# A change to a kernel

A Trainium2 kernel in Tile. Each change is traced through the code before it is run; then its result is given, and at the end why.

## The inputs

From the reference program:

~~~python
kernel_name = 'mk_gnn_resnorm_d2_gnn_r8_f751b6'
~~~

The reference program's inputs, by name, type and shape:

~~~text
x: float32 [6250, 128]
src: int32 [200000]
dst: int32 [200000]
edge_attr_128: float32 [200000, 128]
L0_gnn_Wq: float32 [8, 128, 16]
L0_gnn_Wk: float32 [8, 128, 16]
L0_gnn_Wv: float32 [8, 128, 16]
L0_gnn_Wke: float32 [8, 128, 16]
L0_gnn_Wve: float32 [8, 128, 16]
L0_gnn_gq: float32 [8, 16]
L0_gnn_bq: float32 [8, 16]
L0_gnn_gk: float32 [8, 16]
L0_gnn_bk: float32 [8, 16]
L0_gnn_gv: float32 [8, 16]
L0_gnn_bv: float32 [8, 16]
L0_gnn_gke: float32 [8, 16]
L0_gnn_bke: float32 [8, 16]
L0_gnn_gve: float32 [8, 16]
L0_gnn_bve: float32 [8, 16]
L0_gnn_relk_W: float32 [32, 16]
L0_gnn_relk_b: float32 [16]
L0_gnn_relk_g: float32 [16]
L0_gnn_relk_beta: float32 [16]
L0_gnn_relv_W: float32 [32, 16]
L0_gnn_relv_b: float32 [16]
L0_gnn_relv_g: float32 [16]
L0_gnn_relv_beta: float32 [16]
L0_gnn_z_W: float32 [16, 16]
L0_gnn_z_b: float32 [16]
L0_gnn_z_g: float32 [16]
L0_gnn_z_beta: float32 [16]
L1_gnn_W1: float32 [128, 128]
L1_gnn_b1: float32 [128]
L1_gnn_W2: float32 [128, 128]
L1_gnn_b2: float32 [128]
L1_gnn_W3: float32 [128, 128]
L1_gnn_b3: float32 [128]
~~~

## The kernel

This version passes the check below. Parts that the changes do not touch are left out, as marked.

~~~python
from contextlib import ExitStack
import numpy as np
import concourse.bass as bass
import concourse.tile as tile
from concourse import mybir
from concourse.bass import ds
FT = mybir.dt.float32
BF = mybir.dt.bfloat16
F16 = mybir.dt.float16
I32 = mybir.dt.int32
AF = mybir.ActivationFunctionType
OP = mybir.AluOpType
AX = mybir.AxisListType
PSUM = bass.MemoryType.PSUM
DRAM = bass.MemoryType.DRAM
N, E, H = 6250, 200000, 8
NTL = 49
NP = NTL * 128
NR = 6400
G, T = 56, 28
GE = G and T * 128
EP = G * GE
# ... lines 23 to 27 left out
class Gnn:
    def __init__(self, ctx, tc, et, xt, x, srcg, dstg, dstr, dstj, dstf, ds0, dge, srcf, wt, vec, blk, rows, wl, cst, out):
        self.ctx, self.tc, self.nc = ctx, tc, tc.nc
        self.et, self.xt, self.x, self.srcg, self.dstg = et, xt, x, srcg, dstg
        self.dstr, self.dstj, self.dstf, self.srcf = dstr, dstj, dstf, srcf
        self.ds0, self.dge = ds0, dge
        self.wt, self.vec, self.blk, self.rows, self.wl, self.cst, self.out = wt, vec, blk, rows, wl, cst, out
        self.run()
    def dram(self, name, shape, dt):
        return self.dpool.tile(shape, dt, name=name)
    def run(self):
        ctx, tc, nc = self.ctx, self.tc, self.nc
        self.dpool = ctx.enter_context(tc.tile_pool(name="dram", bufs=1, space=DRAM))
        self.cp = ctx.enter_context(tc.tile_pool(name="cp", bufs=1))
        self.TAB = self.dram("TAB", [NP, 240], FT)
        self.Q3 = self.dram("Q3", [NR, 384], BF)
        self.AGG = self.dram("AGG", [NR, 128], FT)
        self.NID = self.dram("NID", [NP, 1], I32)
# ... lines 46 to 53 stand in the diff
                self.fp = c.enter_context(tc.tile_pool(name="fastc", bufs=1))
                self.fast_l0()
                self.build_a()
                self.fast_l1()
        with cmp.Else():
            with ExitStack() as c:
                self.sp = c.enter_context(tc.tile_pool(name="slowc", bufs=1))
                self.slow_l0()
                self.slow_l1()
    def consts(self):
        nc, cp = self.nc, self.cp
        cst = cp.tile([128, 376], FT, name="cst")
        nc.sync.dma_start(cst, self.cst)
        self.HB, self.PM, self.ident = cst[:, 0:120], cst[:, 120:248], cst[:, 248:376]
        self.bm8 = cp.tile([128, 8], FT, name="bm8")
        nc.vector.tensor_reduce(self.bm8, cst[:, 248:376].rearrange("p (h d) -> p h d", d=16), axis=AX.X, op=OP.add)
        self.vc = cp.tile([128, len(VEC)], FT, name="vc")
        nc.scalar.dma_start(self.vc, self.vec)
        self.eps = cp.tile([128, 1], FT, name="eps")
        nc.vector.memset(self.eps, EPS)
        self.pidx_i = cp.tile([128, 1], I32, name="pidx_i")
        nc.gpsimd.iota(self.pidx_i, pattern=[[0, 1]], base=0, channel_multiplier=1)
        self.pidx = cp.tile([128, 1], FT, name="pidx")
        nc.vector.tensor_copy(self.pidx, self.pidx_i)
        ii = cp.tile([128, 128], I32, name="iota_i")
        nc.gpsimd.iota(ii, pattern=[[1, 128]], base=0, channel_multiplier=0)
        self.iota = cp.tile([128, 128], FT, name="iota")
        nc.vector.tensor_copy(self.iota, ii)
        self.iob = cp.tile([128, 128], BF, name="iob")
        nc.vector.tensor_copy(self.iob, ii)
        self.identb = cp.tile([128, 128], BF, name="identb")
        nc.vector.tensor_copy(self.identb, self.ident)
        nd = self.nd = cp.tile([128, NR // 128], I32, name="nd")
        nc.gpsimd.iota(nd, pattern=[[128, NR // 128]], base=0, channel_multiplier=1)
        nc.sync.dma_start(self.NID.rearrange("(i p) o -> p (i o)", p=128), nd[:, :NTL])
    def exp_ln_table(self):
        nc = self.nc
        i = mybir.InstLoadActFuncSet(name=nc.get_next_instruction_name(), act_func_set_id=6,
                                     engine=mybir.EngineType.Activation)
        nc.scalar.add_instruction(i)
    def col(self, n):
        return self.vc[:, VI[n]:VI[n] + 1]
    def weights(self):
# ... lines 97 to 105 stand in the diff
        self.w123 = cp.tile([128, 3, 128], FT, name="w123")
        nc.sync.dma_start(self.w123, self.wl)
        with tc.tile_pool(name="wp", bufs=1) as wp, tc.tile_pool(name="wps", bufs=2, space=PSUM) as ps:
            wt = wp.tile([128, 5, 128], FT, name="wt_sb")
            nc.sync.dma_start(wt, self.wt)
            blk = wp.tile([128, 5, 128], FT, name="blk_sb")
            nc.scalar.dma_start(blk, self.blk)
            WQ, WK, WV, WKE, WVE = range(5)
            HB, PM = self.HB, self.PM
# ... lines 115 to 120 left out
            mmw(WKE, HB, 120, self.ewu[:, 0:120])
            mmw(WVE, HB, 120, self.ewu[:, 120:240])
            mmw(WQ, HB, 120, self.nwu[:, 0:120])
            mmw(WK, HB, 120, self.nwu[:, 120:240])
            mmw(WV, HB, 120, self.nwu[:, 240:360])
# ... lines 126 to 130 left out
            for yi, g, wi, dst in ((0, "gke", WKE, self.ewt[:, 0:120]), (2, "gve", WVE, self.ewt[:, 120:240]),
                                   (1, "gk", WK, self.nwt[:, 128:248]), (3, "gv", WV, self.nwt[:, 248:368])):
# ... lines 133 to 140 left out
            mmw(WQ, m, 128, self.nwt[:, 0:128])
            def bc(n):
                return self.col(n).to_broadcast([128, 128])
            p = ps.tile([128, 512], FT, name="wpp")
            nc.tensor.matmul(p[:, 0:128], bc("bq"), mq, start=True, stop=True)
            for o, b1, y1, b2, y2, b3 in ((128, "bk", 1, "bke", 0, "kb"), (248, "bv", 3, "bve", 2, "vb")):
                nc.tensor.matmul(p[:, o:o + 120], bc(b1), y[:, y1, :], start=True, stop=False)
                nc.tensor.matmul(p[:, o:o + 120], bc(b2), y[:, y2, :], start=False, stop=False)
                nc.tensor.matmul(p[:, o:o + 120], bc(b3), HB, start=False, stop=True)
            nc.vector.tensor_copy(self.nct, p[:, :368])
# ... lines 151 to 154 left out
    def rsq(self, out, in_, tmp):
        nc = self.nc
        nc.scalar.activation(tmp, in_, AF.Ln, bias=self.eps, scale=1.0 / 16)
        nc.scalar.activation(out, tmp, AF.Exp, scale=-0.5)
    def nodes(self):
        tc, nc = self.tc, self.nc
        B = 7
        with tc.tile_pool(name="np", bufs=2) as wk, tc.tile_pool(name="nps", bufs=2, space=PSUM) as ps:
            zt = wk.tile([128, 384], BF, name="zt")
            nc.vector.memset(zt, 0.0)
            nc.sync.dma_start(self.Q3[NP:NR, :], zt)
            for b in range(NTL // B):
                xb = wk.tile([128, B * 128], FT, name="xb")
                nc.sync.dma_start(xb, self.xt[:, b * B * 128:(b + 1) * B * 128])
                sq = wk.tile([128, B, 360], FT, name="sq")
                for i in range(B):
                    pu = ps.tile([128, 512], FT, name="pu")
                    nc.tensor.matmul(pu[:, :360], xb[:, i * 128:(i + 1) * 128], self.nwu, start=True, stop=True)
                    nc.scalar.activation(sq[:, i, :], pu[:, :360], AF.Square)
                var = wk.tile([128, B * 24], FT, name="var")
                nc.vector.tensor_reduce(var, sq.rearrange("p b (h d) -> p (b h) d", d=15), axis=AX.X, op=OP.add)
                r = wk.tile([128, B, 24], FT, name="r")
                lt = wk.tile([128, B * 24], FT, name="lt")
                self.rsq(r.rearrange("p b h -> p (b h)"), var, lt)
                res = wk.tile([128, B, 368], FT, name="res")
                for i in range(B):
                    pt = ps.tile([128, 512], FT, name="pt")
                    nc.tensor.matmul(pt[:, :368], xb[:, i * 128:(i + 1) * 128], self.nwt, start=True, stop=True)
                    nc.vector.tensor_mul(res[:, i, 0:120].rearrange("p (h d) -> p h d", d=15),
                                         pt[:, 0:120].rearrange("p (h d) -> p h d", d=15),
                                         r[:, i, 0:8].unsqueeze(2).to_broadcast([128, 8, 15]))
                    nc.vector.tensor_mul(res[:, i, 120:128], pt[:, 120:128], r[:, i, 0:8])
                    nc.vector.tensor_mul(res[:, i, 128:368].rearrange("p (h d) -> p h d", d=15),
                                         pt[:, 128:368].rearrange("p (h d) -> p h d", d=15),
                                         r[:, i, 8:24].unsqueeze(2).to_broadcast([128, 16, 15]))
                nc.vector.tensor_add(res, res, self.nct.unsqueeze(1).to_broadcast([128, B, 368]))
                q3 = wk.tile([128, B, 3, 128], BF, name="q3")
                self.split3(wk, [q3[:, :, k, :] for k in range(3)], res[:, :, 0:128], [128, B, 128])
                rows = slice(b * B * 128, (b + 1) * B * 128)
                nc.sync.dma_start(self.TAB[rows, :].rearrange("(b p) f -> p b f", p=128), res[:, :, 128:368])
                nc.sync.dma_start(self.Q3[rows, :].rearrange("(b p) f -> p b f", p=128),
                                  q3.rearrange("p b k f -> p b (k f)"))
# ... lines 197 to 203 left out
    def index(self):
        tc, nc, cp = self.tc, self.nc, self.cp
        NC = NR // 128
        self.OFF = self.dram("OFF", [NR + 128], FT)
        self.OD = self.dram("OD", [NR, 2], FT)
        self.DREL = self.dram("DREL", [G, GE], BF)
        self.bgi = cp.tile([128, G], I32, name="bgi")
        with tc.tile_pool(name="ip", bufs=1) as wk, tc.tile_pool(name="ipr", bufs=3) as wr, \
                tc.tile_pool(name="ips", bufs=1, space=PSUM) as ps:
# ... lines 213 to 229 left out
            jbi = wk.tile([128, NC], I32, name="jbi")
# ... lines 231 to 234 left out
            nc.vector.tensor_scalar(jb, cnt, -1.0, 0.0, op0=OP.add, op1=OP.max)
# ... lines 236 to 238 left out
            for i in range(NC):
                rw = wr.tile([128, 448], I32, name="rw")
                nc.gpsimd.indirect_dma_start(out=rw, out_offset=None, in_=d448,
                                             in_offset=bass.IndirectOffsetOnAxis(ap=jbi[:, i:i + 1], axis=0))
# ... lines 243 to 245 left out
            nc.vector.scalar_tensor_tensor(cnt, jb, 448.0, cnt2, op0=OP.mult, op1=OP.add)
            pT = ps.tile([NC, 128], FT, name="ipT")
            nc.tensor.transpose(pT, cnt, self.ident)
            od = wk.tile([NC, 128, 2], FT, name="od")
            offT = wk.tile([NC, 128], FT, name="offT")
            nc.vector.tensor_copy(offT, pT)
            nc.vector.tensor_copy(od[:, :, 0], pT)
            tail = wk.tile([1, 128], FT, name="tail")
            nc.vector.memset(tail, float(EP))
            nc.sync.dma_start(self.OFF[0:NR].rearrange("(a b) -> a b", b=128), offT)
            nc.sync.dma_start(self.OFF[NR:NR + 128].rearrange("(a b) -> a b", b=128), tail)
            nxt = wk.tile([NC, 128], FT, name="nxt")
            nc.sync.dma_start(nxt, self.OFF[1:NR + 1].rearrange("(a b) -> a b", b=128))
            nc.vector.tensor_sub(od[:, :, 1], nxt, offT)
            dg = wk.tile([NC, 128], FT, name="dgT")
            nc.vector.tensor_copy(dg, od[:, :, 1])
            nc.sync.dma_start(self.DEG.rearrange("(a b) o -> a (b o)", b=128), dg)
            nc.sync.dma_start(self.OD.rearrange("(a b) o -> a (b o)", b=128), od.rearrange("a b o -> a (b o)"))
            dj = wk.tile([G, GE], I32, name="dj")
            nc.scalar.dma_start(dj, self.dstj)
            dr = wk.tile([G, GE], BF, name="drb")
# ... lines 267 to 269 left out
            nc.scalar.dma_start(self.DREL, dr)
            W = EP // 128
            da = wk.tile([128, W], I32, name="da")
            db = wk.tile([128, W], I32, name="db")
            dc = wk.tile([128, W], I32, name="dc")
# ... lines 275 to 280 left out
            nc.vector.tensor_reduce(v[:, 0:1], jf, axis=AX.X, op=OP.max)
            nc.vector.tensor_tensor(jf, da, dc, op=OP.is_equal)
            nc.vector.scalar_tensor_tensor(jg, da, float(N), jf, op0=OP.is_lt, op1=OP.mult)
            nc.vector.tensor_reduce(v[:, 1:2], jg, axis=AX.X, op=OP.max)
            sp = wk.tile([128, G], FT, name="sp")
            nc.vector.tensor_sub(sp, dgf[:, 1, :], dgf[:, 0, :])
            nc.vector.tensor_scalar(sp, sp, -127.0, None, op0=OP.add)
            nc.vector.tensor_reduce(v[:, 2:3], sp, axis=AX.X, op=OP.max)
            nc.vector.tensor_reduce(v[:, 3:4], v[:, 0:3], axis=AX.X, op=OP.max)
            pv = ps.tile([1, 128], FT, name="ipv")
            nc.tensor.transpose(pv, v[:, 3:4], self.ident)
            vm = wk.tile([1, 1], FT, name="vm")
            nc.vector.tensor_reduce(vm, pv, axis=AX.X, op=OP.max)
            nc.vector.tensor_scalar(vm, vm, 0.0, None, op0=OP.is_le)
            fl = cp.tile([1, 1], I32, name="fl")
            nc.vector.tensor_copy(fl, vm)
        return nc.values_load(fl[0:1, 0:1], min_val=0, max_val=1, skip_runtime_bounds_check_because="a comparison's result")
# ... lines 298 to 394 stand in the diff
                nc.gpsimd.indirect_dma_start(out=run, out_offset=None, in_=QF[:, :],
# ... lines 396 to 411 stand in the diff
                nc.vector.tensor_copy(l3[:, 0, :], se)
# ... lines 413 to 455 stand in the diff
        self.A = [self.dram(f"A{c}", [128, NTL, w], F16) for c, (_, w) in enumerate(self.CH)]
        NB = 25
        PAIRS = NP // 2
        with tc.tile_pool(name="ba", bufs=1) as w1, tc.tile_pool(name="bw", bufs=2) as wk, \
                tc.tile_pool(name="bps", bufs=2, space=PSUM) as ps:
            odp = w1.tile([128, NB, 4], FT, name="odp")
            nc.vector.memset(odp, 0.0)
            ov = self.OD.rearrange("(q two) o -> q (two o)", two=2)
            nc.sync.dma_start(odp[:, :24, :], ov[0:3072, :].rearrange("(k p) o -> p k o", p=128))
            nc.sync.dma_start(odp[:64, 24, :], ov[3072:3136, :])
            oi = w1.tile([128, NB, 2], I32, name="oip")
            nc.vector.tensor_copy(oi, odp[:, :, 0:4:2])
            nidp = w1.tile([128, NB, 2], I32, name="nidp")
            nc.gpsimd.iota(nidp, pattern=[[256, NB], [1, 2]], base=0, channel_multiplier=2)
            nidf = w1.tile([128, NB, 2], FT, name="nidf")
            nc.vector.tensor_copy(nidf, nidp)
            par = w1.tile([128, 2], FT, name="par")
            nc.vector.memset(par[:, 0:1], 0.0)
            nc.vector.memset(par[:, 1:2], 49.0)
            lo2 = w1.tile([128, NB * 128, 2], BF, name="lo2")
            hi2 = w1.tile([128, NB * 128, 2], BF, name="hi2")
            io49 = w1.tile([128, 98], BF, name="io49")
# ... lines 478 to 480 left out
            for k0 in range(0, NB, KB):
                sr = wk.tile([128, KB, 2, 64], I32, name="sr")
                for k in range(KB):
                    for q in range(2):
                        nc.gpsimd.indirect_dma_start(out=sr[:, k, q, :], out_offset=None, in_=sf,
                                                     in_offset=bass.IndirectOffsetOnAxis(ap=oi[:, k0 + k, q:q + 1], axis=0))
                sh = [128, KB, 2, 64]
                dg = odp[:, k0:k0 + KB, 1:4:2].unsqueeze(3).to_broadcast(sh)
                it = self.iota[:, :64].unsqueeze(1).unsqueeze(1).to_broadcast(sh)
                m1 = wk.tile(sh, FT, name="m1")
                m2 = wk.tile(sh, FT, name="m2")
                t1 = wk.tile(sh, FT, name="t1")
                ti = wk.tile(sh, I32, name="ti")
                nc.vector.tensor_tensor(m1, it, dg, op=OP.is_lt)
                nc.vector.tensor_tensor(m2, it, dg, op=OP.is_gt)
                nc.vector.tensor_mul(t1, sr, m1)
                nc.vector.tensor_scalar(m2, m2, 12800.0, None, op0=OP.mult)
                nc.vector.tensor_add(t1, t1, m2)
                nc.vector.tensor_tensor(m2, it, dg, op=OP.is_equal)
                nc.vector.tensor_mul(m2, m2, nidf[:, k0:k0 + KB, :].unsqueeze(3).to_broadcast(sh))
                nc.vector.tensor_add(ti, t1, m2)
                li = wk.tile(sh, I32, name="li")
# ... lines 503 to 506 left out
                nc.vector.tensor_add(m2, m2, par.unsqueeze(1).unsqueeze(3).to_broadcast(sh))
                for k in range(KB):
                    for src, dst in ((m1, lo2), (m2, hi2)):
                        pT = ps.tile([128, 128], FT, name="bT")
                        nc.tensor.transpose(pT, src[:, k].rearrange("p q s -> p (q s)"), self.ident)
                        nc.scalar.copy(dst[:, (k0 + k) * 128:(k0 + k + 1) * 128, :], pT.unsqueeze(2).to_broadcast([128, 128, 2]))
            PB = 10
            for c, (n0, w) in enumerate(self.CH):
                at = wk.tile([128, NTL, 512], F16, name="at")
                p0, np_ = n0 // 2, w // 2
                for b in range(0, np_, PB):
                    n = min(PB, np_ - b)
                    ol = wk.tile([128, PB, 128], BF, name="ol", bufs=3)
                    oh = wk.tile([128, PB, 98], BF, name="oh", bufs=3)
                    for o, io, v, m in ((ol, self.iob, lo2, 64), (oh, io49, hi2, 49)):
                        sh = [128, n, m, 2]
                        nc.vector.tensor_tensor(o[:, :n, :].rearrange("p n (m t) -> p n m t", t=2),
                                                io.rearrange("p (m t) -> p m t", t=2).unsqueeze(1).to_broadcast(sh),
                                                v[:, p0 + b:p0 + b + n, :].unsqueeze(2).to_broadcast(sh), op=OP.is_equal)
# ... lines 526 to 535 left out
    def fast_l1(self):
        tc, nc = self.tc, self.nc
        X1 = self.dram("X1", [128, NP], FT)
        with ExitStack() as cx:
            w1 = cx.enter_context(tc.tile_pool(name="f1", bufs=1))
# ... lines 541 to 551 left out
            with tc.tile_pool(name="fp", bufs=2) as wk, tc.tile_pool(name="fps", bufs=1, space=PSUM) as ps:
# ... lines 553 to 576 left out
            with tc.tile_pool(name="gw", bufs=2) as wk, tc.tile_pool(name="gps", bufs=2, space=PSUM) as ps:
# ... lines 578 to 597 left out
                for l in range(3):
# ... lines 599 to 601 left out
                    for c, (n0, w) in enumerate(self.CH):
# ... lines 603 to 614 left out
                        if l < 2:
                            sq = wk.tile([128, 512], FT, name="sqn")
# ... lines 617 to 636 left out
                            o = wk.tile([128, 4, 128], FT, name="of")
# ... lines 638 to 644 left out
    def ranges(self):
        tc, nc = self.tc, self.nc
        self.LH = self.dram("LH", [2, NTL], I32)
        with tc.tile_pool(name="rp", bufs=1) as wk, tc.tile_pool(name="rps", bufs=1, space=PSUM) as ps:
# ... lines 649 to 688 left out
    def slow_l0(self):
        tc, nc = self.tc, self.nc
        self.QK = self.dram("QK", [G * 128, T * 8], FT)
# ... lines 692 to 698 left out
        et = self.et.rearrange("g f c -> (g f) c")
        with tc.tile_pool(name="s1", bufs=2) as wk, tc.tile_pool(name="s1p", bufs=2, space=PSUM) as ps:
            with tc.For_i(0, G) as g:
                g = self.gid(g)
                eb = wk.tile([128, GE], FT, name="eb")
# ... lines 704 to 707 left out
                qk = wk.tile([128, T, 8], FT, name="qk")
                yn = wk.tile([128, T, 120], FT, name="yn")
                for j in range(T):
# ... lines 711 to 717 left out
                    pu = ps.tile([128, 512], FT, name="pu")
                    nc.tensor.matmul(pu[:, :240], e, self.ewu, start=True, stop=True)
                    nc.tensor.matmul(pu[:, 256:496], e, self.ewt, start=True, stop=True)
                    sq = wk.tile([128, 240], FT, name="sq")
                    nc.scalar.activation(sq, pu[:, :240], AF.Square)
                    v = wk.tile([128, 2, 16], FT, name="v")
                    lt = wk.tile([128, 16], FT, name="lt")
# ... lines 725 to 733 left out
                    lt2 = wk.tile([128, 16], FT, name="lt")
# ... lines 735 to 738 left out
                    pr = wk.tile([128, 120], FT, name="pr")
# ... lines 740 to 749 left out
        with tc.tile_pool(name="s2", bufs=2) as wk, tc.tile_pool(name="s2a", bufs=1) as w1, \
                tc.tile_pool(name="s2p", bufs=1, space=PSUM) as ps:
            with tc.For_i(0, NTL) as i:
                i = self.nid(i)
                lo, hi = self.lohi(lh, i)
                mx = w1.tile([128, 8], FT, name="mx")
# ... lines 756 to 760 left out
                for step in range(2):
                    with tc.For_i(lo, hi) as g:
                        g = self.gid(g)
                        qk = wk.tile([128, T, 8], FT, name="qk")
# ... lines 765 to 769 left out
                        for j in range(T):
# ... lines 771 to 778 left out
                            mk = wk.tile([128, 128], FT, name="mk")
# ... lines 780 to 784 left out
                            else:
# ... lines 786 to 792 left out
                                t1 = wk.tile([128, 1], FT, name="t1")
# ... lines 794 to 801 left out
        with tc.tile_pool(name="s3", bufs=2) as wk:
            with tc.For_i(0, G) as g:
# ... lines 804 to 806 left out
                qk = wk.tile([128, T, 8], FT, name="qk")
# ... lines 808 to 811 left out
                for j in range(T):
                    nc.gpsimd.indirect_dma_start(out=ls[:, j, :], out_offset=None, in_=self.LSE[:, :],
                                                 in_offset=bass.IndirectOffsetOnAxis(ap=ix[:, j:j + 1], axis=0))
# ... lines 815 to 828 left out
    def slow_sum(self, fill, dest, src):
        tc, nc = self.tc, self.nc
        with tc.tile_pool(name="ss", bufs=2) as wk, tc.tile_pool(name="ssa", bufs=1) as w1, \
                tc.tile_pool(name="ssp", bufs=1, space=PSUM) as ps:
            with tc.For_i(0, NTL) as i:
                i = self.nid(i)
                lo, hi = self.lohi(self.lh, i)
                acc = w1.tile([128, 128], FT, name="acc")
# ... lines 837 to 839 left out
                with tc.For_i(lo, hi) as g:
# ... lines 841 to 851 left out
                    oh = wk.tile([128, T, 128], FT, name="oh")
# ... lines 853 to 863 left out
        nc.vector.tensor_reduce(s, xv, axis=AX.X, op=OP.add)
# ... lines 865 to 870 left out
        nc.vector.tensor_reduce(v, q, axis=AX.X, op=OP.add)
# ... lines 872 to 875 left out
    def finish_batch(self, wk, ps, b, out):
        nc, B = self.nc, 7
        rows = slice(b * B * 128, (b + 1) * B * 128)
        ag = wk.tile([128, B, 128], FT, name="ag")
# ... lines 880 to 885 left out
        at = wk.tile([128, B, 128], FT, name="at")
# ... lines 887 to 907 left out
    def slow_l1(self):
        tc, nc, cp = self.tc, self.nc, self.sp
# ... lines 910 to 913 left out
        with tc.tile_pool(name="fp", bufs=2) as wk, tc.tile_pool(name="fps", bufs=1, space=PSUM) as ps:
# ... lines 915 to 917 left out
        AL = self.dram("AL", [NR, 128], FT)
        prev = cp.tile([128, NTL, 128], FT, name="prev")
        brow = cp.tile([128, 3, 128], FT, name="brow")
        nc.sync.dma_start(brow, bass.AP(tensor=self.rows.tensor, offset=3 * 128, ap=[[0, 128], [128, 3], [1, 128]]))
        B = 7
        for l in range(3):
            src = self.x1 if l == 0 else xg
            with tc.tile_pool(name="lp", bufs=2) as wk, tc.tile_pool(name="lps", bufs=2, space=PSUM) as ps:
                for b in range(NTL // B):
# ... lines 927 to 929 left out
                    at = wk.tile([128, B, 128], FT, name="at")
                    nc.scalar.copy(at, pT[:, :B, :])
                    ph = ps.tile([128, 8, 128], FT, name="ph")
                    for i in range(B):
                        nc.tensor.matmul(ph[:, i, :], at[:, i, :], self.w123[:, l, :], start=True, stop=True)
                    hs = wk.tile([128, B, 128], FT, name="hs")
                    nc.vector.tensor_mul(hs, ph[:, :B, :], self.isq[:, b * B:(b + 1) * B].unsqueeze(2).to_broadcast([128, B, 128]))
                    nc.sync.dma_start(HT[b * B * 128:(b + 1) * B * 128, :].rearrange("(b p) f -> p b f", p=128), hs)
            def fill(g, ix, m, wk):
                for j in range(T):
                    nc.gpsimd.indirect_dma_start(out=m[:, j, :], out_offset=None, in_=HT[:, :],
                                                 in_offset=bass.IndirectOffsetOnAxis(ap=ix[:, j:j + 1], axis=0))
            self.slow_sum(fill, AL, True)
            if l == 0:
                xg = cp.tile([128, NTL, 128], FT, name="xg")
            with tc.tile_pool(name="lq", bufs=2) as wk:
                for b in range(NTL // B):
                    rows = slice(b * B * 128, (b + 1) * B * 128)
                    bs = slice(b * B, (b + 1) * B)
# ... lines 949 to 953 left out
                    nc.vector.tensor_mul(a, a, self.isq[:, bs].unsqueeze(2).to_broadcast([128, B, 128]))
                    nc.vector.tensor_add(a, a, brow[:, l:l + 1, :].to_broadcast([128, B, 128]))
                    if l < 2:
                        sq = wk.tile([128, B, 128], FT, name="sq")
                        nc.scalar.activation(sq, a, AF.Square)
                        s = wk.tile([128, B], FT, name="s")
                        nc.vector.tensor_reduce(s, sq, axis=AX.X, op=OP.add)
                        nc.scalar.activation(s, s, AF.Sqrt)
                        nc.vector.tensor_scalar(s, s, 1e-8, None, op0=OP.add)
                        nc.vector.reciprocal(s, s)
                        nc.vector.tensor_mul(a, a, s.unsqueeze(2).to_broadcast([128, B, 128]))
# ... lines 965 to 971 left out
                        for i in range(B):
                            t = b * B + i
                            n = min(128, N - t * 128)
                            nc.sync.dma_start(self.out[t * 128:t * 128 + n, :], o[:n, i, :])
def layout(inp):
    def a(n):
        return np.asarray(inp[n])
    def pad(v, n, fill):
        return np.concatenate([v, np.full((n - v.shape[0],) + v.shape[1:], fill, v.dtype)])
# ... lines 981 to 996 stand in the diff
    r["srcf"] = pad(src, EP + 64, 0)
    hd = [a(L + n).transpose(0, 2, 1).reshape(128, 128) for n in ("Wq", "Wk", "Wv", "Wke", "Wve")]
    r["wt"] = np.ascontiguousarray(np.stack(hd, 1))
    def t8(v):
        return np.tile(v, 8)
    c = [a(L + n).reshape(128) for n in ("gq", "bq", "gk", "bk", "gv", "bv", "gke", "bke", "gve", "bve")]
    c += [t8(a(L + n)) for n in ("relk_g", "relk_b", "relk_beta", "relv_b", "relv_g", "relv_beta")]
    c += [a("L1_gnn_" + n) for n in ("b1", "b2", "b3")]
    r["vec"] = np.ascontiguousarray(np.stack(c, 1))
    def bd(m):
        o = np.zeros((128, 128), m.dtype)
# ... lines 1008 to 1010 left out
    wk, wv = a(L + "relk_W"), a(L + "relv_W")
    r["blk"] = np.ascontiguousarray(np.stack([bd(wk[:16].T), bd(wk[16:].T), bd(wv[:16].T), bd(wv[16:].T), bd(a(L + "z_W"))], 1))
    r["rows"] = np.stack([t8(a(L + "z_b")), t8(a(L + "z_g")), t8(a(L + "z_beta"))] + [a("L1_gnn_" + n) for n in ("b1", "b2", "b3")])
    r["wl"] = np.ascontiguousarray(np.stack([a("L1_gnn_W1"), a("L1_gnn_W2"), a("L1_gnn_W3")], 1))
    hb = np.zeros((16, 15))
    for k in range(1, 16):
        hb[:k, k - 1] = 1.0
        hb[k, k - 1] = -k
        hb[:, k - 1] /= np.sqrt(k * (k + 1.0))
    cst = np.zeros((128, 376), np.float32)
    for h in range(8):
        cst[h * 16:h * 16 + 16, h * 15:h * 15 + 15] = hb
        cst[h * 16:h * 16 + 16, 120 + h * 16:136 + h * 16] = np.eye(16) - 1.0 / 16
    cst[:, 248:376] = np.eye(128)
    r["cst"] = cst
    return r
def kernel(**inputs):
# ... lines 1028 to 1031 left out
    for name, v in layout(inputs).items():
        arrays[f"in_{name}_dram"] = v
        args[name] = nc.dram_tensor(f"in_{name}_dram", v.shape, mybir.dt.from_np(v.dtype), kind="ExternalInput").ap()
    args["out"] = nc.dram_tensor("out_0_dram", (N, 128), FT, kind="ExternalOutput").ap()
# ... lines 1036 to 1039 left out
~~~

## The check

Each version is built for the chip and then run in the instruction-level simulator with its race detector on. The run must end, and the outputs must be finite and agree with the reference within bounds. A version can fail by a data race, a semaphore race, a deadlock, NaN or inf, wrong values, a read of memory that it has not written, or a refusal by the build. The simulator fills memory that was never written with NaN and refuses most reads of bytes that still belong to an earlier tile. Tile gives a tile its slot at its first write; tiles of one tag take their slots in the order in which the code first writes them, while other ready work may be reordered; a deadlock over slots is found when the kernel is built.

## Change 1, to the kernel above

~~~diff
--- before.py
+++ after.py
@@ -46,8 +46,9 @@
         self.DEG = self.dram("DEG", [NR, 1], FT)
         self.exp_ln_table()
         self.consts()
-        self.weights()
-        self.nodes()
+        with tc.tile_pool(name="nwp", bufs=1) as self.nwp:
+            self.weights()
+            self.nodes()
         fast = self.index()
         with tc.If(fast > 0) as cmp:
             with ExitStack() as c:
@@ -97,9 +98,9 @@
         tc, nc, cp = self.tc, self.nc, self.cp
         self.ewu = cp.tile([128, 240], FT, name="ewu")
         self.ewt = cp.tile([128, 240], FT, name="ewt")
-        self.nwu = cp.tile([128, 360], FT, name="nwu")
-        self.nwt = cp.tile([128, 368], FT, name="nwt")
-        self.nct = cp.tile([128, 368], FT, name="nct")
+        self.nwu = self.nwp.tile([128, 360], FT, name="nwu")
+        self.nwt = self.nwp.tile([128, 368], FT, name="nwt")
+        self.nct = self.nwp.tile([128, 368], FT, name="nct")
         self.zm = cp.tile([128, 128], FT, name="zm")
         self.zrows = cp.tile([128, 3, 128], FT, name="zrows")
         nc.sync.dma_start(self.zrows, bass.AP(tensor=self.rows.tensor, offset=0, ap=[[0, 128], [128, 3], [1, 128]]))
@@ -298,97 +299,129 @@
     def fast_l0(self):
         tc, nc = self.tc, self.nc
         HT_ = T // 2
+        PARTS = ((0, 8), (8, 14))
         QF = self.dram("QF", [EP + 128, 8], FT)
         with ExitStack() as c:
             wk = c.enter_context(tc.tile_pool(name="lw", bufs=2))
             w1 = c.enter_context(tc.tile_pool(name="lw1", bufs=1))
             ps = c.enter_context(tc.tile_pool(name="lps", bufs=1, space=PSUM))
-            z = w1.tile([128, 3584], FT, name="mz", tag="eb", bufs=2)
+            z = w1.tile([128, 1920], FT, name="mz", tag="sq", bufs=3)
             nc.gpsimd.memset(z, 0.0)
             q = (EP + 128) * 8 // 128
             qv = QF.rearrange("(p a) b -> p (a b)", p=128)
-            for a in range(0, q, 3584):
-                n = min(3584, q - a)
+            for a in range(0, q, 1920):
+                n = min(1920, q - a)
                 nc.sync.dma_start(qv[:, a:a + n], z[:, :n])
             av = self.AGG.rearrange("(p a) b -> p (a b)", p=128)
-            for a in range(0, NR, 3584):
-                n = min(3584, NR - a)
-                nc.scalar.dma_start(av[:, a:a + n], z[:, :n])
-            sidx = w1.tile([128, G, T], I32, name="sidx")
-            nc.scalar.dma_start(sidx, self.srcg.rearrange("(g p) j -> p g j", p=128))
-            S = {}
-            def stage_a(g):
-                eb = w1.tile([128, GE], FT, name="eb", bufs=2)
-                nc.sync.dma_start(eb, self.et[g])
-                ohT = w1.tile([128, GE], BF, name="ohT", bufs=3)
-                nc.sync.dma_start(ohT, bass.AP(tensor=self.DREL.tensor, offset=self.DREL.offset + g * GE, ap=[[0, 128], [1, GE]]))
-                nc.vector.tensor_scalar(ohT, ohT, self.pidx, None, op0=OP.is_equal)
-                qw = wk.tile([128, 384], BF, name="qw")
+            for a in range(0, NR, 1920):
+                n = min(1920, NR - a)
+                nc.sync.dma_start(av[:, a:a + n], z[:, :n])
+            EB, SI, OH, QW, ODW, Y, R1, R2, QK, SQ, L3, M, ACC = ({} for _ in range(13))
+            def hd(ap):
+                return ap.rearrange("p t (h d) -> p t h d", d=15)
+            def load(h):
+                g, hf = divmod(h, 2)
+                eb = EB[h] = w1.tile([128, HT_ * 128], FT, name="eb", bufs=3)
+                nc.sync.dma_start(eb, self.et[g, :, hf * HT_ * 128:(hf + 1) * HT_ * 128])
+                if hf == 0:
+                    si = SI[g] = w1.tile([128, T], I32, name="si", bufs=3)
+                    nc.sync.dma_start(si, self.srcg[g * 128:(g + 1) * 128, :])
+            def load_g(g):
+                oh = OH[g] = w1.tile([128, GE], BF, name="ohT", bufs=3)
+                nc.sync.dma_start(oh, bass.AP(tensor=self.DREL.tensor, offset=self.DREL.offset + g * GE, ap=[[0, 128], [1, GE]]))
+            def load_win(g):
+                qw = QW[g] = wk.tile([128, 384], BF, name="qw")
                 nc.gpsimd.indirect_dma_start(out=qw, out_offset=None, in_=self.Q3[:, :],
                                              in_offset=bass.IndirectOffsetOnAxis(ap=self.bgi[:, g:g + 1], axis=0))
-                qk = wk.tile([128, T, 8], FT, name="qk")
-                r2v = wk.tile([128, T, 8], FT, name="r2v")
-                ys = []
-                for hf in range(2):
-                    t0 = hf * HT_
-                    sq = wk.tile([128, HT_, 240], FT, name="sq")
-                    for b in range(0, HT_, 2):
-                        pu = ps.tile([128, 2, 240], FT, name="pu", bufs=2)
-                        for k in range(2):
-                            j = t0 + b + k
-                            nc.tensor.matmul(pu[:, k, :], eb[:, j * 128:(j + 1) * 128], self.ewu, start=True, stop=True)
-                        nc.scalar.activation(sq[:, b:b + 2, :], pu, AF.Square)
-                    v = wk.tile([128, HT_ * 16], FT, name="v")
-                    lt = wk.tile([128, HT_ * 16], FT, name="lt")
-                    r1 = wk.tile([128, HT_, 16], FT, name="r1")
-                    nc.vector.tensor_reduce(v, sq.rearrange("p t (h d) -> p (t h) d", d=15), axis=AX.X, op=OP.add)
-                    self.rsq(r1.rearrange("p t h -> p (t h)"), v, lt)
-                    y = w1.tile([128, HT_, 240], FT, name="y", bufs=5)
-                    ys.append(y)
-                    for b in range(0, HT_, 2):
-                        pt = ps.tile([128, 2, 240], FT, name="pt", bufs=2)
-                        for k in range(2):
-                            j = t0 + b + k
-                            nc.tensor.matmul(pt[:, k, :], eb[:, j * 128:(j + 1) * 128], self.ewt, start=True, stop=True)
-                        nc.vector.tensor_mul(y[:, b:b + 2, :].rearrange("p t (h d) -> p (t h) d", d=15),
-                                             pt.rearrange("p t (h d) -> p (t h) d", d=15),
-                                             r1[:, b:b + 2, :].rearrange("p t h -> p (t h)").unsqueeze(2).to_broadcast([128, 32, 15]))
-                        for k in range(2):
-                            nc.gpsimd.indirect_dma_start(
-                                out=y[:, b + k, :], out_offset=None, in_=self.TAB[:, :],
-                                in_offset=bass.IndirectOffsetOnAxis(ap=sidx[:, g, t0 + b + k:t0 + b + k + 1], axis=0),
-                                compute_op=OP.add)
-                    s2 = wk.tile([128, HT_, 240], FT, name="sq")
-                    for b in range(0, HT_, 7):
-                        nc.scalar.activation(s2[:, b:b + 7, :], y[:, b:b + 7, :], AF.Square)
-                    v2 = wk.tile([128, HT_ * 16], FT, name="v")
-                    lt2 = wk.tile([128, HT_ * 16], FT, name="lt")
-                    r2 = wk.tile([128, HT_, 16], FT, name="r1")
-                    nc.vector.tensor_reduce(v2, s2.rearrange("p t (h d) -> p (t h) d", d=15), axis=AX.X, op=OP.add)
-                    self.rsq(r2.rearrange("p t h -> p (t h)"), v2, lt2)
-                    nc.scalar.copy(r2v[:, t0:t0 + HT_, :], r2[:, :, 8:16])
-                    pr = w1.tile([128, HT_, 120], FT, name="pr")
-                    cc = wk.tile([128, HT_, 8], FT, name="cc")
-                    for b in range(0, HT_, 4):
-                        n = min(4, HT_ - b)
-                        pq = ps.tile([128, 4, 128], FT, name="pq")
-                        for k in range(n):
-                            j = t0 + b + k
-                            for m in range(3):
-                                nc.tensor.matmul(pq[:, k, :], ohT[:, j * 128:(j + 1) * 128], qw[:, m * 128:(m + 1) * 128],
-                                                 start=(m == 0), stop=(m == 2))
-                        nc.vector.tensor_mul(pr[:, b:b + n, :], y[:, b:b + n, 0:120], pq[:, :n, 0:120])
-                        nc.scalar.copy(cc[:, b:b + n, :], pq[:, :n, 120:128])
-                    s = wk.tile([128, HT_, 8], FT, name="s")
-                    nc.vector.tensor_reduce(s, pr.rearrange("p t (h d) -> p t h d", d=15), axis=AX.X, op=OP.add)
-                    nc.vector.tensor_mul(s, s, r2[:, :, 0:8])
-                    nc.vector.tensor_add(qk[:, t0:t0 + HT_, :], s, cc)
-                nc.sync.dma_start(QF[g * GE:(g + 1) * GE, :].rearrange("(p j) h -> p (j h)", j=T), qk.rearrange("p j h -> p (j h)"))
-                S[g] = (ohT, ys, qk, r2v)
-            def stage_b(g):
-                od = wk.tile([128, 2], FT, name="odw")
+                od = w1.tile([128, 2], FT, name="odw", bufs=3)
                 nc.gpsimd.indirect_dma_start(out=od, out_offset=None, in_=self.OD[:, :],
                                              in_offset=bass.IndirectOffsetOnAxis(ap=self.bgi[:, g:g + 1], axis=0))
+                ODW[g] = od
+            def onehot(g, a):
+                s = slice(a * GE // 2, (a + 1) * GE // 2)
+                nc.vector.tensor_scalar(OH[g][:, s], OH[g][:, s], self.pidx, None, op0=OP.is_equal)
+            def u_pair(h, b):
+                eb = EB[h]
+                part = 0 if b < 4 else 1
+                if b in (0, 4):
+                    SQ["u", h, part] = w1.tile([128, 8, 240], FT, name="squ", tag="sq", bufs=3)
+                sq = SQ["u", h, part]
+                o = 2 * b - PARTS[part][0]
+                pu = ps.tile([128, 2, 240], FT, name="pu", bufs=2)
+                for k in range(2):
+                    j = 2 * b + k
+                    nc.tensor.matmul(pu[:, k, :], eb[:, j * 128:(j + 1) * 128], self.ewu, start=True, stop=True)
+                nc.scalar.activation(sq[:, o:o + 2, :], pu, AF.Square)
+            def red(kind, h, part, R):
+                t0, t1 = PARTS[part]
+                n = t1 - t0
+                sq = SQ.pop((kind, h, part))
+                if part == 0:
+                    R[h] = w1.tile([128, HT_, 16], FT, name="r" + kind, bufs=2 if kind == "u" else 5)
+                v = wk.tile([128, 128], FT, name="v", bufs=4)
+                nc.vector.tensor_reduce(v[:, :n * 16], sq[:, :n, :].rearrange("p t (h d) -> p (t h) d", d=15), axis=AX.X, op=OP.add)
+                self.rsq(R[h][:, t0:t1, :].rearrange("p t h -> p (t h)"), v[:, :n * 16], v[:, :n * 16])
+            def t_pair(h, b):
+                g, hf = divmod(h, 2)
+                eb = EB[h]
+                if b == 0:
+                    Y[h] = w1.tile([128, HT_, 240], FT, name="y", bufs=5)
+                y = Y[h]
+                pt = ps.tile([128, 2, 240], FT, name="pt", bufs=2)
+                for k in range(2):
+                    j = 2 * b + k
+                    nc.tensor.matmul(pt[:, k, :], eb[:, j * 128:(j + 1) * 128], self.ewt, start=True, stop=True)
+                nc.vector.tensor_mul(y[:, 2 * b:2 * b + 2, :].rearrange("p t (h d) -> p (t h) d", d=15),
+                                     pt.rearrange("p t (h d) -> p (t h) d", d=15),
+                                     R1[h][:, 2 * b:2 * b + 2, :].rearrange("p t h -> p (t h)").unsqueeze(2).to_broadcast([128, 32, 15]))
+                for k in range(2):
+                    j = 2 * b + k
+                    nc.gpsimd.indirect_dma_start(
+                        out=y[:, j, :], out_offset=None, in_=self.TAB[:, :],
+                        in_offset=bass.IndirectOffsetOnAxis(ap=SI[g][:, hf * HT_ + j:hf * HT_ + j + 1], axis=0),
+                        compute_op=OP.add)
+            def y2(h, part, a, n):
+                if a == PARTS[part][0]:
+                    SQ["y", h, part] = w1.tile([128, 8, 240], FT, name="sqy", tag="sq", bufs=3)
+                sq = SQ["y", h, part]
+                o = a - PARTS[part][0]
+                nc.scalar.activation(sq[:, o:o + n, :], Y[h][:, a:a + n, :], AF.Square)
+            def q_quad(h, b):
+                g, hf = divmod(h, 2)
+                t0 = 4 * b
+                n = min(4, HT_ - t0)
+                part = b // 2
+                if b % 2 == 0:
+                    SQ["p", h, part] = w1.tile([128, 8, 120], FT, name="pr", bufs=2)
+                    if b == 0:
+                        SQ["c", h] = wk.tile([128, HT_, 8], FT, name="cc")
+                pr = SQ["p", h, part]
+                o = t0 - PARTS[part][0]
+                pq = ps.tile([128, 4, 128], FT, name="pq", bufs=2)
+                for k in range(n):
+                    j = hf * HT_ + t0 + k
+                    for m in range(3):
+                        nc.tensor.matmul(pq[:, k, :], OH[g][:, j * 128:(j + 1) * 128], QW[g][:, m * 128:(m + 1) * 128],
+                                         start=(m == 0), stop=(m == 2))
+                nc.vector.tensor_mul(pr[:, o:o + n, :], Y[h][:, t0:t0 + n, 0:120], pq[:, :n, 0:120])
+                nc.scalar.copy(SQ["c", h][:, t0:t0 + n, :], pq[:, :n, 120:128])
+            def q_red(h, part):
+                t0, t1 = PARTS[part]
+                pr = SQ.pop(("p", h, part))
+                if part == 0:
+                    SQ["s", h] = wk.tile([128, HT_, 8], FT, name="s")
+                nc.vector.tensor_reduce(SQ["s", h][:, t0:t1, :], hd(pr[:, :t1 - t0, :]), axis=AX.X, op=OP.add)
+            def logits(h):
+                g, hf = divmod(h, 2)
+                s, cc = SQ.pop(("s", h)), SQ.pop(("c", h))
+                if hf == 0:
+                    QK[g] = w1.tile([128, T, 8], FT, name="qk", bufs=4)
+                nc.vector.tensor_mul(s, s, R2[h][:, :, 0:8])
+                nc.vector.tensor_add(QK[g][:, hf * HT_:(hf + 1) * HT_, :], s, cc)
+                nc.sync.dma_start(QF[h * GE // 2:(h + 1) * GE // 2, :].rearrange("(p j) h -> p (j h)", j=HT_),
+                                  QK[g][:, hf * HT_:(hf + 1) * HT_, :].rearrange("p j h -> p (j h)"))
+            def lse_a(g):
+                od = ODW[g]
                 oi = wk.tile([128, 1], I32, name="oi")
                 nc.vector.tensor_scalar(oi, od[:, 0:1], float(GE * (g + 1)), None, op0=OP.min)
                 run = wk.tile([128, 512], FT, name="run")
@@ -396,16 +429,22 @@
                                              in_offset=bass.IndirectOffsetOnAxis(ap=oi, axis=0))
                 mk = wk.tile([128, 64], FT, name="mk")
                 nc.vector.tensor_scalar(mk, self.iota[:, :64], od[:, 1:2], -BIG, op0=OP.is_ge, op1=OP.mult)
+                SQ["l", g] = (run, mk)
+            def lse_b(g):
+                run, mk = SQ.pop(("l", g))
                 xm = wk.tile([128, 8, 64], FT, name="xm")
                 nc.vector.tensor_add(xm, run.rearrange("p (s h) -> p h s", h=8), mk.unsqueeze(1).to_broadcast([128, 8, 64]))
                 mx = wk.tile([128, 8], FT, name="mx")
                 nm = wk.tile([128, 8], FT, name="nm")
-                se = wk.tile([128, 8], FT, name="se")
                 nc.vector.tensor_reduce(mx, xm, axis=AX.X, op=OP.max)
                 nc.vector.tensor_scalar(nm, mx, -1.0, None, op0=OP.mult)
+                se = wk.tile([128, 8], FT, name="se")
                 for h in range(8):
                     nc.scalar.activation(xm[:, h, :], xm[:, h, :], AF.Exp, bias=nm[:, h:h + 1], accum_out=se[:, h:h + 1])
                 nc.scalar.activation(se, se, AF.Ln)
+                SQ["se", g] = (se, mx)
+            def lse_c(g):
+                se, mx = SQ.pop(("se", g))
                 nc.vector.tensor_add(se, se, mx)
                 l3 = wk.tile([128, 3, 8], BF, name="l3")
                 t = wk.tile([128, 8], FT, name="lt8")
@@ -413,43 +452,104 @@
                 nc.vector.tensor_sub(t, se, l3[:, 0, :])
                 nc.vector.tensor_copy(l3[:, 1, :], t)
                 nc.vector.tensor_sub(l3[:, 2, :], t, l3[:, 1, :])
-                return l3
-            def stage_c(g, l3):
-                ohT, ys, qk, r2v = S.pop(g)
-                pl = ps.tile([128, T, 8], FT, name="pl")
-                for j in range(T):
+                L3[g] = l3
+            def lse_x(g, hf):
+                if hf == 0:
+                    L3["p", g] = ps.tile([128, T, 8], FT, name="pl", tag="pq", bufs=2)
+                pl = L3["p", g]
+                for j in range(hf * HT_, (hf + 1) * HT_):
                     for m in range(3):
-                        nc.tensor.matmul(pl[:, j, :], ohT[:, j * 128:(j + 1) * 128], l3[:, m, :], start=(m == 0), stop=(m == 2))
-                acc = ps.tile([128, 128], FT, name="acc")
-                for hf in range(2):
-                    t0 = hf * HT_
-                    m = wk.tile([128, HT_, 128], FT, name="m")
-                    nc.vector.tensor_sub(m[:, :, 120:128], qk[:, t0:t0 + HT_, :], pl[:, t0:t0 + HT_, :])
-                    wv = wk.tile([128, HT_, 8], FT, name="wv")
-                    nc.vector.tensor_mul(wv, m[:, :, 120:128], r2v[:, t0:t0 + HT_, :])
-                    nc.vector.tensor_mul(m[:, :, 0:120].rearrange("p t (h d) -> p t h d", d=15),
-                                         ys[hf][:, :, 120:240].rearrange("p t (h d) -> p t h d", d=15),
-                                         wv.unsqueeze(3).to_broadcast([128, HT_, 8, 15]))
-                    for b in range(0, HT_, 4):
-                        n = min(4, HT_ - b)
-                        pE = ps.tile([128, 4, 128], BF, name="pE")
-                        for k in range(n):
-                            j = t0 + b + k
-                            nc.tensor.transpose(pE[:, k, :], ohT[:, j * 128:(j + 1) * 128], self.identb)
-                        ohE = wk.tile([128, 4, 128], FT, name="ohE")
-                        nc.scalar.copy(ohE[:, :n, :], pE[:, :n, :])
-                        for k in range(n):
-                            j = t0 + b + k
-                            nc.tensor.matmul(acc, ohE[:, k, :], m[:, b + k, :], start=(j == 0), stop=(j == T - 1))
+                        nc.tensor.matmul(pl[:, j, :], OH[g][:, j * 128:(j + 1) * 128], L3[g][:, m, :], start=(m == 0), stop=(m == 2))
+            def v_m(h):
+                g, hf = divmod(h, 2)
+                t0 = hf * HT_
+                pl = L3["p", g]
+                m = M[h] = wk.tile([128, HT_, 128], FT, name="m")
+                nc.vector.tensor_sub(m[:, :, 120:128], QK[g][:, t0:t0 + HT_, :], pl[:, t0:t0 + HT_, :])
+                wv = wk.tile([128, HT_, 8], FT, name="wv")
+                nc.vector.tensor_mul(wv, m[:, :, 120:128], R2[h][:, :, 8:16])
+                nc.vector.tensor_mul(hd(m[:, :, 0:120]), hd(Y[h][:, :, 120:240]), wv.unsqueeze(3).to_broadcast([128, HT_, 8, 15]))
+            def v_tr(h, b):
+                g, hf = divmod(h, 2)
+                t0 = 4 * b
+                n = min(4, HT_ - t0)
+                pE = ps.tile([128, 4, 128], BF, name="pE")
+                for k in range(n):
+                    j = hf * HT_ + t0 + k
+                    nc.tensor.transpose(pE[:, k, :], OH[g][:, j * 128:(j + 1) * 128], self.identb)
+                ohE = wk.tile([128, 4, 128], FT, name="ohE", bufs=3)
+                nc.scalar.copy(ohE[:, :n, :], pE[:, :n, :])
+                M["e", h, b] = ohE
+            def v_seg(h, b):
+                g, hf = divmod(h, 2)
+                t0 = 4 * b
+                n = min(4, HT_ - t0)
+                ohE = M.pop(("e", h, b))
+                if hf == 0 and b == 0:
+                    ACC[g] = ps.tile([128, 128], FT, name="acc")
+                for k in range(n):
+                    j = hf * HT_ + t0 + k
+                    nc.tensor.matmul(ACC[g], ohE[:, k, :], M[h][:, t0 + k, :], start=(j == 0), stop=(j == T - 1))
+            def v_out(g):
                 ag = wk.tile([128, 128], FT, name="agw")
-                nc.scalar.copy(ag, acc)
+                nc.scalar.copy(ag, ACC.pop(g))
                 nc.gpsimd.indirect_dma_start(out=self.AGG[:, :], in_=ag, in_offset=None, compute_op=OP.add,
                                              out_offset=bass.IndirectOffsetOnAxis(ap=self.bgi[:, g:g + 1], axis=0))
-            for g in range(G + 1):
-                if g < G:
-                    stage_a(g)
-                if g:
-                    stage_c(g - 1, stage_b(g - 1))
+            NH = 2 * G
+            load(0)
+            load(1)
+            for k in range(-1, NH + 5):
+                ev = []
+                def at(key, fn, *a):
+                    ev.append((key, len(ev), fn, a))
+                if 0 <= k + 3 - 1 < NH and k + 2 >= 2:
+                    at(0.0, load, k + 2)
+                if 0 <= k + 1 < NH:
+                    for b in range(7):
+                        at((b + 0.5) / 7, u_pair, k + 1, b)
+                    at(0.70, red, "u", k + 1, 0, R1)
+                    at(1.02, red, "u", k + 1, 1, R1)
+                if 0 <= k < NH:
+                    for b in range(7):
+                        at((b + 0.1) / 7, t_pair, k, b)
+                    if k % 2 == 0:
+                        at(0.0, load_g, k // 2)
+                        at(0.9, load_win, k // 2)
+                        at(0.6, onehot, k // 2, 0)
+                        at(0.8, onehot, k // 2, 1)
+                if 0 <= k - 1 < NH:
+                    h = k - 1
+                    at(0.08, y2, h, 0, 0, 4)
+                    at(0.20, y2, h, 0, 4, 4)
+                    at(0.36, red, "y", h, 0, R2)
+                    at(0.40, y2, h, 1, 8, 3)
+                    at(0.50, y2, h, 1, 11, 3)
+                    at(0.66, red, "y", h, 1, R2)
+                    for b in range(4):
+                        at(0.15 + 0.2 * b, q_quad, h, b)
+                    at(0.45, q_red, h, 0)
+                    at(0.90, q_red, h, 1)
+                    at(0.97, logits, h)
+                if k % 2 == 0 and 0 <= k // 2 - 2 < G:
+                    g = k // 2 - 2
+                    at(-0.01, lse_a, g)
+                    at(0.45, lse_b, g)
+                    at(0.62, lse_c, g)
+                    at(0.70, lse_x, g, 0)
+                    at(0.78, lse_x, g, 1)
+                    at(0.84, v_m, 2 * g)
+                    at(0.94, v_m, 2 * g + 1)
+                if k % 2 == 1 and 0 <= (k - 5) // 2 < G:
+                    g = (k - 5) // 2
+                    for hf in range(2):
+                        for b in range(4):
+                            at(0.05 + 0.45 * hf + 0.1 * b, v_tr, 2 * g + hf, b)
+                            at(0.20 + 0.45 * hf + 0.1 * b, v_seg, 2 * g + hf, b)
+                    at(0.99, v_out, g)
+                for _, _, fn, a in sorted(ev, key=lambda e: e[:2]):
+                    if hasattr(self, 'mark'):
+                        self.mark(f'{fn.__name__}{a[:2]}')
+                    fn(*a)
     CH = [(c * 512, 512) for c in range(12)] + [(6144, 128)]
     def build_a(self):
         tc, nc = self.tc, self.nc
@@ -981,16 +1081,17 @@
     L = "L0_gnn_"
     r = {}
     ea = pad(a("edge_attr_128"), EP, 0)
-    r["et"] = np.ascontiguousarray(ea.reshape(G, 128, T, 128).transpose(0, 3, 2, 1).reshape(G, 128, GE))
+    r["et"] = np.ascontiguousarray(ea.reshape(G, 2, 128, T // 2, 128).transpose(0, 4, 1, 3, 2).reshape(G, 128, GE))
     x = pad(a("x"), NP, 0)
     r["xt"] = np.ascontiguousarray(x.T)
     r["x"] = x
     src, dst = a("src"), a("dst")
     sp, dp = pad(src, EP, 0), pad(dst, EP, N)
-    r["srcg"] = sp.reshape(G * 128, T)
-    r["dstg"] = dp.reshape(G * 128, T)
+    halves = (G, 2, 128, T // 2)
+    r["srcg"] = np.ascontiguousarray(sp.reshape(halves).transpose(0, 2, 1, 3).reshape(G * 128, T))
+    r["dstg"] = np.ascontiguousarray(dp.reshape(halves).transpose(0, 2, 1, 3).reshape(G * 128, T))
     r["dstr"] = dp.reshape(G, GE)
-    r["dstj"] = np.ascontiguousarray(dp.reshape(G, 128, T).transpose(0, 2, 1).reshape(G, GE))
+    r["dstj"] = np.ascontiguousarray(dp.reshape(halves).transpose(0, 1, 3, 2).reshape(G, GE))
     r["dstf"] = pad(dst, EP + 64, N)
     r["ds0"] = np.ascontiguousarray(dp[::448])
     r["dge"] = np.stack([dp[::GE], dp[GE - 1::GE]])
~~~

### Trace

1. Hunks in order.
 - `run`: a scoped pool `nwp` around `weights` and `nodes`.
 - `weights`: `nwu`, `nwt`, `nct` move from `cp` to `nwp`.
 - `fast_l0`: the zero fill uses a 1920-column `z` on tag `sq`; stages a/b/c become half-group functions, h = 0..111, driven by a sorted event list for k = -1..116; tags `eb`, `si`, `ohT`, `odw`, `sq`, `ru`, `ry`, `y`, `pr`, `qk`, `v`, `ohE`, `pq` get new counts, and `pl` shares `pq`.
 - `lse_*`, `v_*`: the old stages b and c, split.
 - `layout`: `et`, `srcg`, `dstg`, `dstj` are permuted by halves.

2. `nwp`. Are the three tiles read after the pool closes? The printed readers are the matmuls and add in `nodes`, all inside the `with`. The slow path prints `ewu` and `ewt` only. Left-out lines do not decide. Tile orders reuse of the freed bytes.

3. Layout. EP = 56·3584 = 200704; a half is 1792 = 128·14 edges. `et` becomes [G, f, half, j, p], so column hf·1792 + j·128 + p holds edge h·1792 + p·14 + j. `dstj` uses `(0, 1, 3, 2)`, giving the same column. `srcg` uses `(0, 2, 1, 3)`: row p, column hf·14 + j. `load` takes `hf * HT_ * 128`, `t_pair` indexes `SI[g]` with `hf * HT_ + j`, and `q_quad` slices `OH` with the global j. `logits` writes QF row h·1792 + p·14 + j, which is the original edge position, so OFF runs still address QF correctly. In the slow path `et`, `srcg` and `dstg` share one permutation inside a group.

4. Zero fill. QF has 200832·8/128 = 12552 columns: six chunks of 1920 and one of 1032. AGG has 6400: three chunks and 640. `z` is 7680 bytes, equal to `squ` and `sqy`. All rows are covered, including EP..EP+127.

5. First trips. `load(0)` and `load(1)` come first. k=-1: u_pair(0) for seven b, with reds of part 0 at 0.70 and part 1 at 1.02; R1[0] is complete. k=0: load(2), load_g(0), t_pair(0), u_pair(1), onehot halves at 0.6 and 0.8, load_win(0) at 0.9. k=1: y2(0), q_quad(0), logits(0). Each dictionary key is filled before it is popped. The odd test at k=-1 gives (-6)//2 = -3, skipped.

6. Tag `sq`, three slots: can it cycle? In a middle round, u part 0 is first written at 0.071, y part 0 at 0.08, and y part 0 is reduced at 0.36. y part 1 comes at 0.40 and u part 1 at 0.643, making u0, y1, u1: three live. Reds at 0.66, 0.70 and 1.02 free all three before the next round. Every release precedes its successor in code order.

7. Longer lives. Y[2g] is written in round 2g and last read by `v_m` at 0.84 of round 2g+4, where Y[2g+4] is the fifth slot; Y[2g+5] comes one round later. R2 (five) has at most four live. EB[k+2] in round k replaces EB[k-1], whose last `t_pair` was in round k-1. R1[k+2] at 0.70 of round k+1 replaces R1[k], last read at 0.871 of round k. OH[g] ends in `v_tr` of round 2g+5 and OH[g+3] is loaded in round 2g+6. QW[g+2] in round 2g+4 follows `q_quad(2g+1)` in round 2g+2. ODW[g+3] in round 2g+6 follows `lse_a(g)` in 2g+4. SI[g+3] and QK[g+4] are later still.

8. PSUM banks: `pu` 2, `pt` 2, `pq` 2, `pE` 1, `acc` 1 = 8, the number the Trainium skill's PSUM page states. Does `pl` block `pq`? In an even round pq b=2 is at 0.55, `pl` at 0.70, pq b=3 at 0.75 in the other slot; `pl` is freed by `v_m` at 0.94. `v_m` needs QK, R2 and Y of finished earlier rounds only, so there is no cycle. The next `q_quad` at 0.15 follows.

9. Accumulation bits. A `first_mm` clears a whole bank's bits, on the 32-partition quadrants it writes, but no data, per the skill's PSUM page. In `pq` and `pl` each three-matmul group finishes before the next starts, so no open sum is lost. `acc` has its own bank, with `start=(j == 0)` once per group and stop at j=27. `pE` receives BF transposes without accumulation.

10. The riskiest read: `lse_a(g)` gathers 64 QF rows from min(off, 3584(g+1)), so it reaches at most row 3584(g+1)+63, the first rows of half 2g+2. `logits(2g+2)` is at 0.97 of round 2g+3; `lse_a(g)` is at -0.01 of round 2g+4, after it. Does the gather wait for that DMA? QF is a DRAM pool tile and both accesses name it, so Tile supplies the wait. At g=55 the rows EP..EP+63 are zeros. Clamped or degree-0 nodes give finite values times a zero one-hot.

11. `v_*`. M[2g] and M[2g+1] fill both `m` slots in round 2g+4, are consumed in 2g+5, and are rewritten in 2g+6. `v_tr` at 0.05, 0.15, ... and `v_seg` 0.15 later keep at most two or so `ohE` live of three. `v_out` at 0.99 reads `acc` after seg at 0.95. AGG adds all go through one tracked DRAM tile, so each waits for the previous one, as accumulating DMAs need.

12. Operands. Vector instructions have one PSUM input at most (`pt`, `pq`, `pl`); GpSimd touches none. `rsq` in place on `v` runs on ScalarE with tracked dependencies. `pr` slices split d=15 evenly; the part-1 reduction takes 6 columns of 8, only those written. `hasattr(self, 'mark')` is false in the printed class.

13. Space. New large tags: eb 21504, ohT 21504, sq 23040, y 67200, pr 7680, m 14336, others about 33000: about 188 KB. The old tags sum to about 198 KB, and `cp` loses 4.4 KB. Space shrinks.

14. Last trips. `lse_a(55)` is at k=114, `v_out(55)` at k=115; k=116 is empty. All 56 groups drain.

15. Nothing fails in the printed lines. The riskiest new access is the QF gather across the group border, closed by `logits` of half 2g+2 preceding `lse_a(g)` and by tracking on QF. The forecast is a pass; the left-out readers of moved names are the remaining doubt.

Verdict before the run: it passes the check (chance of passing: 87 in 100).

### Result

The version passed the check.

## Why change 1 passed

A near version deadlocked:

~~~text
DeadlockException: Deadlock detected!
Tile ohT_2019 (needed by I-2020, InstDMACopy from kernel.py::331) is waiting for a slot of tag 'ohT' (without tag= or offset=, a tile's tag is its name) of pool 'lw1' (bufs=3); all of that tag's slots are held by ohT_1262, ohT_1309, ohT_1625.
Tile pq_2349 (needed by I-2350, InstMatmult from kernel.py::404) is waiting for a slot of tag 'pq' (without tag= or offset=, a tile's tag is its name) of pool 'lps' (bufs=1); all of that tag's slots are held by pq_2305.
If the tiles on a line above must be live at the same time, raise bufs= for their tag or give some of them another tag.
  line 1135, in kernel: with tile.TileContext(nc) as tc, ExitStack() as ctx:
~~~

From that version to this one (the hunks that bear on the fault; 5 others are left out):

~~~diff
--- before.py
+++ after.py
@@ -306,5 +306,4 @@
             w1 = c.enter_context(tc.tile_pool(name="lw1", bufs=1))
             ps = c.enter_context(tc.tile_pool(name="lps", bufs=1, space=PSUM))
-            c.enter_context(tc.manual_schedule())
             z = w1.tile([128, 1920], FT, name="mz", tag="sq", bufs=3)
             nc.gpsimd.memset(z, 0.0)
@@ -328,6 +327,7 @@
                     si = SI[g] = w1.tile([128, T], I32, name="si", bufs=3)
                     nc.sync.dma_start(si, self.srcg[g * 128:(g + 1) * 128, :])
-                    oh = OH[g] = w1.tile([128, GE], BF, name="ohT", bufs=3)
-                    nc.sync.dma_start(oh, bass.AP(tensor=self.DREL.tensor, offset=self.DREL.offset + g * GE, ap=[[0, 128], [1, GE]]))
+            def load_g(g):
+                oh = OH[g] = w1.tile([128, GE], BF, name="ohT", bufs=3)
+                nc.sync.dma_start(oh, bass.AP(tensor=self.DREL.tensor, offset=self.DREL.offset + g * GE, ap=[[0, 128], [1, GE]]))
             def load_win(g):
                 qw = QW[g] = wk.tile([128, 384], BF, name="qw")
@@ -398,5 +398,5 @@
                 pr = SQ["p", h, part]
                 o = t0 - PARTS[part][0]
-                pq = ps.tile([128, 4, 128], FT, name="pq")
+                pq = ps.tile([128, 4, 128], FT, name="pq", bufs=2)
                 for k in range(n):
                     j = hf * HT_ + t0 + k
@@ -457,5 +456,5 @@
             def lse_x(g, hf):
                 if hf == 0:
-                    L3["p", g] = ps.tile([128, T, 8], FT, name="pl")
+                    L3["p", g] = ps.tile([128, T, 8], FT, name="pl", tag="pq", bufs=2)
                 pl = L3["p", g]
                 for j in range(hf * HT_, (hf + 1) * HT_):
@@ -515,8 +514,8 @@
                         at((b + 0.1) / 7, t_pair, k, b)
                     if k % 2 == 0:
-                        at(0.05, load_win, k // 2)
-                        at(0.3, onehot, k // 2, 0)
-                    else:
-                        at(0.3, onehot, k // 2, 1)
+                        at(0.0, load_g, k // 2)
+                        at(0.9, load_win, k // 2)
+                        at(0.6, onehot, k // 2, 0)
+                        at(0.8, onehot, k // 2, 1)
                 if 0 <= k - 1 < NH:
                     h = k - 1
@@ -532,21 +531,23 @@
                     at(0.90, q_red, h, 1)
                     at(0.97, logits, h)
-                if k % 2 == 1 and 0 <= (k - 3) // 2 - 1 < G:
-                    g = (k - 3) // 2 - 1
-                    at(0.10, lse_a, g)
-                    at(0.34, lse_b, g)
-                    at(0.55, lse_c, g)
-                    at(0.62, lse_x, g, 0)
-                    at(0.74, lse_x, g, 1)
-                    at(0.78, v_m, 2 * g)
-                    at(0.92, v_m, 2 * g + 1)
-                if k % 2 == 0 and 0 <= (k - 4) // 2 - 1 < G:
-                    g = (k - 4) // 2 - 1
+                if k % 2 == 0 and 0 <= k // 2 - 2 < G:
+                    g = k // 2 - 2
+                    at(-0.01, lse_a, g)
+                    at(0.45, lse_b, g)
+                    at(0.62, lse_c, g)
+                    at(0.70, lse_x, g, 0)
+                    at(0.78, lse_x, g, 1)
+                    at(0.84, v_m, 2 * g)
+                    at(0.94, v_m, 2 * g + 1)
+                if k % 2 == 1 and 0 <= (k - 5) // 2 < G:
+                    g = (k - 5) // 2
                     for hf in range(2):
                         for b in range(4):
                             at(0.05 + 0.45 * hf + 0.1 * b, v_tr, 2 * g + hf, b)
-                            at(0.12 + 0.45 * hf + 0.1 * b, v_seg, 2 * g + hf, b)
+                            at(0.20 + 0.45 * hf + 0.1 * b, v_seg, 2 * g + hf, b)
                     at(0.99, v_out, g)
                 for _, _, fn, a in sorted(ev, key=lambda e: e[:2]):
+                    if hasattr(self, 'mark'):
+                        self.mark(f'{fn.__name__}{a[:2]}')
                     fn(*a)
     CH = [(c * 512, 512) for c in range(12)] + [(6144, 128)]
~~~

The place that decides is the three slots of `ohT`. `at(0.0, load_g, k // 2)` first writes OH[g] in round 2g. Its last reader, `v_tr`, runs in round 2g+5 under `(k - 5) // 2`. OH[g+3] takes that slot in round 2g+6, after the last read.

The near version loaded OH inside `load(h)`, in round 2g-2 for g ≥ 1 (OH[0] by the opening `load(0)`), and read it until round 2g+6 under `(k - 4) // 2 - 1`. OH[g+3] was then due in round 2g+4, before `lse_x(g)` in 2g+5 and `v_tr(g)` in 2g+6. At least four groups were needed in three slots. The message fits: ohT_2019 waits while three hold; likely g=3 against g=0, 1 and 2.

It also names pq_2349 waiting on pq_2305 with `bufs=1`. Why pq_2305 stays held is not named; likely a follow-on under `tc.manual_schedule()`. This version removes that line and gives `pq` and `pl` two shared slots; each edit alone is not run.

The rule, from the message: a tile waits until a slot of its tag is released. The build stopped, so nothing reached a chip.

The trace in hindsight. The forecast was right. Step 7 decided it: OH[g] ends in round 2g+5 and OH[g+3] is loaded in 2g+6, the lifetime the near version broke. One false remark there: "SI[g+3] and QK[g+4] are later still". SI[g+3] comes from `load(2g+6)` in round 2g+4, earlier than 2g+6; it stays harmless, since the last `t_pair` reading SI[g] is in round 2g+1. QK[g+4], first written in round 2g+9, is later. Step 1 is also wrong that `ohT` and `y` get new counts: both sides of the diff print `bufs=3` and `bufs=5` for them. Step 15 names the QF gather as riskiest, but the near run broke on `ohT` slots. Steps 2 and 15 left doubt about unprinted readers of `nwu`, `nwt` and `nct`; the pass settles that for the simulated run.

To carry over. When a stage pipeline is re-timed, compute for each tag the round of a tile's last read and the round in which the tile `bufs` later is first written; where the first comes before the second in code order, no more than `bufs` tiles of the tag are live at once in that order.
